# A change to a kernel

A Trainium2 kernel in raw Bass for eight cores. Each change is traced through the code before it is run; then its result is given, and at the end why.

## The inputs

From the reference program:

~~~python
kernel_name = 'mk_hybrid_d2_jaxref_1024_d737d4'
~~~

The reference program's inputs, by name, type and shape, before any split over the cores:

~~~text
L0_attn_a_x: float32 [8, 2048, 1024]
L0_attn_a_W_qkv: float32 [3072, 1024]
L0_attn_a_W_out: float32 [1024, 1024]
L0_attn_a_b_out: float32 [1024]
L0_attn_b_W_q: float32 [1024, 1024]
L0_attn_b_W_k: float32 [1024, 1024]
L0_attn_b_W_v: float32 [1024, 1024]
L0_attn_b_W_o: float32 [1024, 1024]
L0_attn_b_k_lod1: float32 [64, 2048]
L0_attn_b_v_lod1: float32 [64, 2048]
L0_attn_b_k_lod2: float32 [64, 2048]
L0_attn_b_v_lod2: float32 [64, 2048]
L0_ffn_w12: float32 [8, 2048, 1024]
L0_ffn_w3: float32 [8, 1024, 1024]
L0_ffn_shared_w1: float32 [4096, 1024]
L0_ffn_shared_w2: float32 [4096, 1024]
L0_ffn_shared_w3: float32 [1024, 4096]
L0_ffn_router_w: float32 [8, 1024]
L0_ffn_expert_bias: float32 [8]
L1_attn_a_W_DQ: float32 [1024, 32]
L1_attn_a_b_DQ: float32 [32]
L1_attn_a_W_UQ: float32 [32, 1024]
L1_attn_a_b_UQ: float32 [1024]
L1_attn_a_W_DKV: float32 [1024, 32]
L1_attn_a_b_DKV: float32 [32]
L1_attn_a_W_UK: float32 [32, 1024]
L1_attn_a_b_UK: float32 [1024]
L1_attn_a_W_UV: float32 [32, 1024]
L1_attn_a_b_UV: float32 [1024]
L1_attn_a_W_QR: float32 [32, 256]
L1_attn_a_b_QR: float32 [256]
L1_attn_a_W_KR: float32 [1024, 32]
L1_attn_a_b_KR: float32 [32]
L1_attn_a_W_O: float32 [1024, 1024]
L1_attn_a_b_O: float32 [1024]
L1_attn_b_Wq_w: float32 [1024, 1024]
L1_attn_b_Wq_b: float32 [1024]
L1_attn_b_Wk_w: float32 [1024, 1024]
L1_attn_b_Wk_b: float32 [1024]
L1_attn_b_Wv_w: float32 [1024, 1024]
L1_attn_b_Wv_b: float32 [1024]
L1_attn_b_Wo_w: float32 [1024, 1024]
L1_attn_b_Wo_b: float32 [1024]
L1_ffn_ln_gamma: float32 [1024]
L1_ffn_ln_beta: float32 [1024]
L1_ffn_mu: float32 [1024, 16, 16]
L1_ffn_scale: float32 [1]
L1_ffn_w1: float32 [16, 1024, 256]
L1_ffn_b1: float32 [16, 256]
L1_ffn_w2: float32 [16, 256, 1024]
L1_ffn_b2: float32 [16, 1024]
~~~

## The kernel

This version passes the check below. Parts that the changes do not touch are left out, as marked.

~~~python
import numpy as np
import ml_dtypes
from contextlib import ExitStack, contextmanager
import concourse.bass as bass
import concourse.mybir as mybir
from concourse.bass_utils import run_bass_kernel_spmd
F32 = mybir.dt.float32
BF16 = mybir.dt.bfloat16
AF = mybir.ActivationFunctionType
ALU = mybir.AluOpType
AX = mybir.AxisListType
BF = ml_dtypes.bfloat16
D = 1024
N = 2048
NT = N // 128
DC = D // 128
# ... lines 17 to 145 left out
class P:
# ... lines 147 to 155 left out
    def sem(self, name):
# ... lines 157 to 160 left out
    def put(self, eng, fn, inc, wait):
        w = []
        for it in wait:
            if it is None:
                continue
            self.sem(it[0])
            if self.passed[eng].get(it[0], 0) >= it[1]:
                continue
            self.passed[eng][it[0]] = it[1]
            w = [x for x in w if x[0] != it[0]] + [it]
        tok = None
        if inc:
            self.sem(inc)
            self.cnt[inc] += 16 if inc.startswith("D") else 1
            tok = (inc, self.cnt[inc])
        self.q[eng].append((fn, inc, w))
        return tok
    def mm(self, fn, wait=(), inc=True):
        return self.put("tensor", fn, "pe" if inc else None, wait)
    def ve(self, fn, wait=()):
        return self.put("vector", fn, "dve", wait)
    def sc(self, fn, wait=()):
        return self.put("scalar", fn, "act", wait)
    def po(self, fn, wait=()):
        return self.put("gpsimd", fn, "gp", wait)
    def _emit(self, eng, fn, inc, wait):
# ... lines 187 to 192 left out
        return self.put(eng, fn, inc, w + list(wait or []))
    def t(self, fn, wait=None):
        return self._emit("tensor", fn, "pe", wait)
    def v(self, fn, wait=None):
        return self._emit("vector", fn, "dve", wait)
    def s(self, fn, wait=None):
        return self._emit("scalar", fn, "act", wait)
    def g(self, fn, wait=None):
        return self._emit("gpsimd", fn, "gp", wait)
    def dma(self, fn, wait=None, q="sync", sem=None):
        return self._emit(q, fn, sem or ("Dsy" if q == "sync" else "Dgp"), wait)
# ... lines 204 to 207 left out
    def mmgroup(self, entries):
        last = None
        nn = len(entries)
        for i, (fn, w) in enumerate(entries):
            last = self.t(lambda e, fn=fn, i=i: fn(e, i == 0, i == nn - 1), wait=w)
        return last
    def group(self, fns, wait=()):
        nn = len(fns)
        tok = None
        for i, fn in enumerate(fns):
            tok = self.mm(lambda e, fn=fn, i=i: fn(e, i == 0, i == nn - 1),
                          wait if i == 0 else (), inc=(i == nn - 1))
        return tok
    def bar(self, engines=("tensor", "vector", "scalar", "gpsimd")):
        waits = [(s, cc) for s, cc in self.cnt.items() if cc > 0]
        for en in engines:
            self.put(en, None, None, waits)
# ... lines 225 to 228 left out
    def flush(self, blk):
        for en in ENGINES:
# ... lines 231 to 233 left out
            def runner(e, items=items):
                for fn, inc, waits in items:
                    ahead = waits if fn is None else waits[:-1]
# ... lines 237 to 258 left out
def _sbt(nc, name, shape, dt):
    _UNIQ[0] += 1
    return nc.sbuf_tensor(f"{name}_{_UNIQ[0]}", shape, dt)
# ... lines 262 to 264 left out
def make_ctx(nc, es, p, W, io_names):
    c = Ctx()
    c.nc, c.es, c.p, c.W = nc, es, p, W
    c.hbm = {}
    for name, arr in W.items():
        dt = BF16 if arr.dtype == BF else F32
        c.hbm[name] = nc.dram_tensor(name, list(arr.shape), dt, kind="ExternalInput").ap()
    for name, shape, kind in io_names:
        c.hbm[name] = nc.dram_tensor(name, shape, F32, kind=kind).ap()
    sb = lambda nm, sh, dt=F32: es.enter_context(_sbt(nc, "S_" + nm, sh, dt))
    c.sb = sb
    c.xT = [sb(f"xT{i}", [128, N]) for i in range(DC)]
    c.yT = [sb(f"yT{i}", [128, N], BF16) for i in range(DC)]
    c.ident = sb("ident", [128, 128], BF16)
    c.ones_col_bf = sb("ones_col_bf", [128, 1], BF16)
    c.ones_row_bf = sb("ones_row_bf", [1, 128], BF16)
    c.ones_bf = sb("ones_bf", [128, 128], BF16)
# ... lines 282 to 285 left out
    c.epscol = sb("epscol", [128, 1])
    return c
def load_consts(c):
# ... lines 289 to 293 left out
    for nm, dst in (("ident_bf", c.ident), ("ones_col_bf", c.ones_col_bf),
                    ("ones_row_bf", c.ones_row_bf)):
        tok = p.dma(lambda e, nm=nm, dst=dst: e.dma_start(out=dst[:], in_=c.hbm[nm]))
    p.dwait(tok)
    p.barall()
class Bank:
    def __init__(self, ap):
        self.ap = ap
# ... lines 302 to 385 stand in the diff
    for h in range(2):
        tok = c.p.put("gpsimd", lambda e, h=h: e.dma_start(
            out=dst[:, 4 * h:4 * h + 4, :], in_=src[:, 4 * h:4 * h + 4, col0:col0 + cols]),
            sem, wait)
    return tok
def emit_attn(c, cfg):
    p, nc = c.p, c.nc
    causal = cfg["causal"]
    scale = cfg["scale"]
    with scope(c) as ses:
        E = ses.enter_context
# ... lines 397 to 408 left out
        bank = [Bank(ps[:, 512 * i:512 * (i + 1)]) for i in range(8)]
# ... lines 410 to 416 left out
        w_t = {}
        def load_qk(pr, wait=()):
# ... lines 419 to 423 left out
        for j, nm in enumerate(("bq_col", "bk_col", "bout_col")):
# ... lines 425 to 429 left out
        ytok = {}
# ... lines 431 to 433 left out
        proj_banks = [bank[i] for i in (0, 1, 2, 3)]
        def nxt(banks):
            rot[0] += 1
            return banks[rot[0] % len(banks)]
# ... lines 438 to 452 left out
        def qk_block(pr, j, nb, b, wait=()):
            sl = slice(512 * nb, 512 * (nb + 1))
            w = wqk[pr % 2][j]
            for i in range(DC):
                tok = p.mm(lambda e, i=i: e.matmul(
                    b.ap, w[:, i, :], c.yT[i][:, sl], start=(i == 0), stop=(i == DC - 1)),
                    b.free + [ytok[nb][-1], w_t[pr][j]] if i == 0 else (), inc=(i == DC - 1))
                if i < DC - 1:
                    yield
            dst = qa[pr] if j == 0 else kt_[pr % 2]
            s = scale if j == 0 else 1.0
            if cfg.get("bq_col"):
                ev = p.ve(lambda e: e.tensor_scalar(
                    dst[:, sl], b.ap, bcols[:, 8 * j + pr:8 * j + pr + 1], s,
                    ALU.add, ALU.mult), [tok] + b_t + list(wait))
            else:
                ev = p.ve(lambda e: e.tensor_scalar_mul(dst[:, sl], b.ap, s),
                          [tok] + list(wait))
            b.free = [ev]
            qk_t[(pr, j, nb)] = ev
            qk_t[(pr, "mm")] = tok
            yield
# ... lines 475 to 477 left out
        def norm_bound(pr, banks):
            mx = []
            for j in range(2):
                for nb in range(4):
                    sl = slice(512 * nb, 512 * (nb + 1))
                    src = qa[pr] if j == 0 else kt_[pr % 2]
                    sq = p.ve(lambda e, src=src, sl=sl: e.tensor_mul(
# ... lines 485 to 492 left out
            m1 = p.ve(lambda e: e.tensor_reduce(nb_t[:, 0:1], nb_mx[:, 0:4], AX.X, ALU.max), [m])
            m2 = p.ve(lambda e: e.tensor_reduce(nb_t[:, 1:2], nb_mx[:, 4:8], AX.X, ALU.max), [m])
            m3 = p.ve(lambda e: e.tensor_mul(nb_t[:, 2:3], nb_t[:, 0:1], nb_t[:, 1:2]), [m2])
            l1 = p.sc(lambda e: e.activation(nb_t[:, 3:4], nb_t[:, 2:3], AF.Ln), [m3])
            l2 = p.sc(lambda e: e.activation(nb_t[:, 4:5], nb_t[:, 3:4], AF.Exp, scale=0.5),
                      [l1])
            nb_tok[pr] = p.ve(lambda e: e.tensor_scalar(
                nbias[pr % 2][:], nb_t[:, 4:5], -1.0, -2.0, ALU.mult, ALU.add),
                [l2, exp_last.get(pr - 2)])
            yield
        with scope(c) as les:
            L = ln_bufs(c, les.enter_context)
            if cfg.get("bv_row"):
# ... lines 506 to 524 stand in the diff
                    for i in range(DC):
                        sl = slice(512 * nb, 512 * (nb + 1))
                        L.done.append(p.po(lambda e, i=i, sl=sl: e.tensor_add(
                            c.xT[i][:, sl], c.xT[i][:, sl], c.yT[i][:, sl]),
                            [ytok[nb][i]]))
# ... lines 530 to 532 left out
        pt = [E(_sbt(nc, f"apt{i}", [128, 2, 512], BF16)) for i in range(3)]
# ... lines 534 to 541 left out
        for _ in norm_bound(0, fb):
# ... lines 543 to 574 left out
        for pr in range(8):
# ... lines 576 to 662 left out
    c.ytok = dt("mytok", [N, 1024], BF16)
# ... lines 664 to 667 left out
def moe_cast(c, n, wait=()):
    for _ in range(n):
# ... lines 670 to 673 left out
        rows = slice(128 * e8, 128 * e8 + 128)
        c.mw_t = c.p.put("gpsimd", lambda e, u=u, rows=rows: e.dma_start(
            out=c.mw[u][rows, :], in_=c.hbm["moe_u"][u, rows, :]), "Dmc", wait)
def emit_moe(c):
# ... lines 678 to 680 left out
    with scope(c) as ses:
        E = ses.enter_context
# ... lines 683 to 695 left out
        bank = [Bank(ps[:, 512 * i:512 * (i + 1)]) for i in range(8)]
        rot = [0]
        def nxt(banks):
            rot[0] += 1
            return banks[rot[0] % len(banks)]
        s12_t, s3_t = {}, {}
        def load_s12(k, wait=()):
            if k < 32:
                s12_t[k] = p.put("gpsimd", lambda e: e.dma_start(
                    out=sw12[k % 3][:], in_=c.hbm["moe_sw12_p"][k]), f"Dms{k % 3}", wait)
        def load_s3(u, wait=()):
            if u < 8:
                s3_t[u] = p.put("gpsimd", lambda e: e.dma_start(
                    out=sw3[u % 2][:], in_=c.hbm["moe_sw3_p"][u]), f"Dmt{u % 2}", wait)
# ... lines 710 to 715 left out
        for nm, dst in (("m_ltri", tri), ("m_idf", idf), ("m_tokid", tokid)):
            cst = p.put("sync", lambda e, nm=nm, dst=dst: e.dma_start(
                out=dst[:], in_=c.hbm[nm]), "Dmq", ())
        with scope(c) as les:
# ... lines 720 to 725 left out
            sc, sl_, m8, gt, eq, pre, mk, pm, i0, i1, cum, tot = (
# ... lines 727 to 729 left out
            ne, nt8, st = f32("mne", [8]), f32("mnt", [8]), f32("mst", [8])
# ... lines 731 to 735 left out
            for nm, dst in (("m_iota", iot), ("m_thr", thr16), ("m_pcol", pcol)):
                cst = p.put("sync", lambda e, nm=nm, dst=dst: e.dma_start(
                    out=dst[:], in_=c.hbm[nm]), "Dmq", ())
            zt = p.po(lambda e: e.memset(zero[:], 0.0))
            z_t = p.put("sync", lambda e: e.dma_start(
                out=c.slots.rearrange("(p i) two -> p (i two)", p=128), in_=zero[:]),
                "Dmz", [zt])
# ... lines 743 to 758 stand in the diff
                    b = nxt(bank[0:3])
                    tv = b.ap.bitcast(BF16)
                    w = list(b.free)
                    for i in range(DC):
                        mm = p.mm(lambda e, i=i, nt=nt, tv=tv: e.transpose(
# ... lines 764 to 775 left out
            V = lambda fn, w=(): p.ve(fn, w)
# ... lines 777 to 1044 left out
        for _ in range(26):
# ... lines 1046 to 1056 left out
        for _ in sh:
            pass
        p.barall()
def emit_l0b(c):
    p, nc = c.p, c.nc
    SC = 1.0 / 8.0
    with scope(c) as ses:
        E = ses.enter_context
# ... lines 1065 to 1081 left out
        bank = [Bank(ps[:, 512 * i:512 * (i + 1)]) for i in range(8)]
# ... lines 1083 to 1088 left out
        w_t = {}
        wv_t = {}
        def load_qk(pr, wait=()):
            w_t[pr] = [p.put("gpsimd", lambda e, j=j, k=k: e.dma_start(
                out=wqk[pr % 2][j], in_=c.hbm[f"l0b_w{k}_p"][pr]), f"Dw{k}{pr % 2}", wait)
                for j, k in enumerate("qk")]
        def load_v(g, wait=()):
            wv_t[g] = p.put("gpsimd", lambda e: e.dma_start(
                out=wv[g % 2], in_=c.hbm["l0b_wv_p"][g]), f"Dwv{g % 2}", wait)
# ... lines 1098 to 1107 left out
        ytok = {}
        rot = [0]
        def nxt(banks):
            rot[0] += 1
            return banks[rot[0] % len(banks)]
# ... lines 1113 to 1120 left out
        def v_tile(g, nt, b):
# ... lines 1122 to 1128 left out
            ev = p.sc(lambda e: e.activation(vt[g % 2][:, nt, :], b.ap[:, 0:256], AF.Copy),
                      [tok, av_last.get(2 * g - 3)])
            b.free = [ev]
            v_t[g] = ev
            v_mm[g] = tok
# ... lines 1134 to 1147 stand in the diff
            p.put("gpsimd", lambda e: e.dma_start(out=cos2, in_=c.hbm["rope_cos2"]), "Dl0",
                  ln_done + [spill_t])
            rope_t = p.put("gpsimd", lambda e: e.dma_start(out=sin2, in_=c.hbm["rope_sin2"]),
                           "Dl0", ())
            kl_t = p.put("gpsimd", lambda e: e.dma_start(out=kl2, in_=c.hbm["l0b_klod1gT2"]),
                         "Dl1", ())
        pt = [E(_sbt(nc, f"bpt{i}", [128, 2, 512], BF16)) for i in range(3)]
# ... lines 1155 to 1159 left out
        t1 = E(_sbt(nc, "bt1", [128, 512], F32))
# ... lines 1161 to 1167 left out
        def qk_block(pr, j, nb):
            sl = slice(512 * nb, 512 * (nb + 1))
            w = wqk[pr % 2][j]
            b = nxt(fb)
            for i in range(DC):
                tok = p.mm(lambda e, i=i, b=b: e.matmul(
                    b.ap, w[:, i, :], c.yT[i][:, sl], start=(i == 0), stop=(i == DC - 1)),
                    b.free + [ytok[nb][-1], w_t[pr][j]] if i == 0 else (), inc=(i == DC - 1))
                if i < DC - 1:
                    yield 1
            qk_t[(pr, "mm")] = tok
            dst = qa[pr] if j == 0 else kt_[pr % 2]
            s = SC if j == 0 else 1.0
            e1 = p.ve(lambda e, b=b: e.scalar_tensor_tensor(
                hs[:], b.ap, s, sin2[:, sl], ALU.mult, ALU.mult),
                [tok, rope_t, hs_free[0]] + ln_done)
            e2 = p.ve(lambda e, b=b: e.scalar_tensor_tensor(
                t1[:], b.ap, s, cos2[:, sl], ALU.mult, ALU.mult), [t1_free[0]])
            b.free = [e2]
            yield
            b = nxt(fb)
            pm = p.mm(lambda e, b=b: e.matmul(b.ap, pisb[:], hs[:], start=True, stop=True),
                      b.free + [e1, c_t])
            hs_free[0] = pm
            e3 = p.ve(lambda e, b=b: e.tensor_tensor(dst[:, sl], t1[:], b.ap, ALU.add),
                      [pm, e2] + ([s_last.get(pr - 2)] if j == 1 else []))
            b.free = [e3]
            t1_free[0] = e3
            qk_t[(pr, j, nb)] = e3
            yield
# ... lines 1198 to 1357 left out
        for _ in next_pair(0):
# ... lines 1359 to 1376 left out
        for pr in range(8):
# ... lines 1378 to 1485 left out
def emit_l1a(c):
    p, nc = c.p, c.nc
    SC = float(1.0 / np.sqrt(160.0))
    with scope(c) as ses:
        E = ses.enter_context
# ... lines 1491 to 1506 left out
        pt = [E(_sbt(nc, f"lpt{i}", [128, 2, 512], BF16)) for i in range(4)]
# ... lines 1508 to 1517 left out
        bank = [Bank(ps[:, 512 * i:512 * (i + 1)]) for i in range(8)]
        def cast_in(dst, name, sem):
            return p.put("gpsimd", lambda e: e.dma_start(out=dst, in_=c.hbm[name]), sem, ())
# ... lines 1521 to 1533 left out
        def nxt(banks):
            rot[0] += 1
            return banks[rot[0] % len(banks)]
        fb = [bank[6], bank[7]]
        sq_free = [None]
        def norm_max(src, rows, out, banks, wait):
            sq = p.ve(lambda e: e.tensor_mul(sqk[0:rows, :], src, src), wait + [sq_free[0]])
# ... lines 1541 to 1551 left out
        with scope(c) as les:
            L = ln_bufs(c, les.enter_context)
            ytok = {}
            def latents(nb):
                sl = slice(512 * nb, 512 * (nb + 1))
                b = bank[nb % 2]
                tok = p.group([lambda e, st, sp, i=i: e.matmul(
                    b.ap[0:96, :], wc[:, i, :], c.yT[i][:, sl], start=st, stop=sp)
                    for i in range(DC)], b.free + [ytok[nb][-1], wc_t])
                k_t[nb] = p.ve(lambda e: e.tensor_scalar(
                    ka[0:64, sl], b.ap[0:64, :], bc[0:64, 0:1], None, ALU.add),
                    [tok, bc_t, one_t])
                q_t[nb] = p.ve(lambda e: e.tensor_scalar(
                    cq[0:32, sl], b.ap[64:96, :], bc[64:96, 0:1], None, ALU.add), [tok])
                b.free = [q_t[nb]]
                km_t.append(norm_max(ka[0:65, sl], 65, mxk[:, nb:nb + 1],
                                     [bank[2], bank[3]], [k_t[nb]]))
                for j in range(4):
                    kt = 4 * nb + j
                    tb = bank[2 + j % 2]
                    tv = tb.ap.bitcast(BF16)[:, 0:32]
                    tr = p.mm(lambda e, tv=tv, kt=kt: e.transpose(
                        tv, ka[0:32, 128 * kt:128 * (kt + 1)], c.ident[0:32, 0:32]),
                        tb.free + [k_t[nb]])
# ... lines 1576 to 1589 stand in the diff
        nb_t = {}
        qc_free = [None, None]
        s_done = {}
        e_done = {}
        def prep(u):
# ... lines 1595 to 1597 left out
            mt = None
# ... lines 1599 to 1687 left out
        for _ in prep(0):
# ... lines 1689 to 1756 left out
def emit_smoe(c):
    p, nc = c.p, c.nc
    RING = 4
    with scope(c) as ses:
        E = ses.enter_context
        w1r = [E(_sbt(nc, f"sw1{i}", [128, DC, 256], BF16)) for i in range(RING)]
        w2r = [E(_sbt(nc, f"sw2{i}", [128, 2, 1024], BF16)) for i in range(RING)]
        mub = E(_sbt(nc, "smu", [128, DC, 256], BF16))
        gcol = E(_sbt(nc, "sgc", [128, 8], F32))
        bcol = E(_sbt(nc, "sbc", [128, 8], F32))
        scol = E(_sbt(nc, "ssc", [128, 1], F32))
        b1 = E(_sbt(nc, "sb1", [128, 2, 16], F32))
        xnt = E(_sbt(nc, "sxn", [128, NT, 1024], BF16))
        eT = E(_sbt(nc, "seT", [128, 2, N], BF16))
        combT = E(_sbt(nc, "scb", [128, 2, N], BF16))
        rnt = E(_sbt(nc, "srnt", [128, NT], F32))
        mt = E(_sbt(nc, "smt", [128, NT], F32))
        zt = E(_sbt(nc, "szt", [128, NT], F32))
        cx = [E(_sbt(nc, f"scx{i}", [128, 256], F32)) for i in range(2)]
        cn = [E(_sbt(nc, f"scn{i}", [128, 256], BF16)) for i in range(2)]
        one1 = E(_sbt(nc, "sone", [1, 1], F32))
        tiny = E(_sbt(nc, "stiny", [128, 4], F32))
        ps = E(_pst(nc, "sps", [128, 8 * 512], F32))
        bank = [Bank(ps[:, 512 * i:512 * (i + 1)]) for i in range(8)]
# ... lines 1781 to 1796 stand in the diff
        sm_t = p.dma(lambda e: e.dma_start(
            out=scol[:], in_=c.hbm["sm_scale"].broadcast_to([128, 1])))
        one_t = p.ve(lambda e: e.memset(one1[:], 1.0))
        rot = [0]
# ... lines 1801 to 1807 stand in the diff
            rnrep = les.enter_context(_sbt(nc, "srn", [128, 512], F32))
            sqm = [les.enter_context(_sbt(nc, f"ssq{i}", [128, 512], BF16)) for i in range(2)]
            rmu = les.enter_context(_sbt(nc, "srmu", [128, 256], F32))
            sq_free = [None, None]
            ytok = {}
            b = nxt(work)
            for i in range(DC):
                sq = p.ve(lambda e, i=i: e.tensor_mul(sqm[i % 2][:, 0:256], mub[:, i, :],
# ... lines 1816 to 1819 left out
            m1 = p.ve(lambda e, b=b: e.tensor_scalar_max(rmu[:], b.ap[:, 0:256], 1e-24), [mm])
            b.free = [m1]
            l1 = p.sc(lambda e: e.activation(rmu[:], rmu[:], AF.Ln), [m1])
# ... lines 1823 to 1828 left out
            cb_t = {}
            rn_free = [None]
            cx_free = [None, None]
            cn_free = [None, None]
            xn_t = {}
# ... lines 1834 to 1854 stand in the diff
                    w = tb.free + [yt[-1]]
                    for i in range(DC):
                        mm = p.mm(lambda e, i=i, nt=nt, tv=tv: e.transpose(
                            tv[:, 128 * i:128 * (i + 1)],
                            c.yT[i][:, 128 * nt:128 * (nt + 1)], c.ident[:]),
                            w, inc=(i == DC - 1))
                        w = ()
# ... lines 1862 to 1867 stand in the diff
                        b.ap, mub[:, i, 128 * a:128 * (a + 1)], c.yT[i][:, sl],
                        start=st, stop=sp) for i in range(DC)], b.free + [yt[-1], mu_ok])
# ... lines 1870 to 1875 stand in the diff
                    mm = p.mm(lambda e, j=j, b=b: e.matmul(
                        b.ap[:, j:j + 1], rnrep[0:1, 128 * j:128 * (j + 1)], one1[:],
                        start=True, stop=True), w, inc=(j == 3))
                    w = ()
                rt = p.ve(lambda e, b=b: e.tensor_copy(rnt[:, 4 * nb:4 * nb + 4], b.ap[:, 0:4]),
# ... lines 1881 to 1927 stand in the diff
        hb = [E(_sbt(nc, f"shb{i}", [128, 2, 4, 16], F32)) for i in range(2)]
        so = E(_sbt(nc, "sso", [128, 2, 1024], BF16))
        b2 = E(_sbt(nc, "sb2", [128, 1024], F32))
        hz_t = p.po(lambda e: e.memset(hT[:], 0.0), ln_done)
# ... lines 1932 to 1935 left out
        for a in range(2):
            m1 = p.ve(lambda e, a=a: e.tensor_reduce(tiny[:, a:a + 1], eT[:, a, :], AX.X, ALU.max),
# ... lines 1938 to 1940 left out
            ex = p.sc(lambda e, a=a: e.activation(eT[:, a, :], eT[:, a, :], AF.Exp,
                                                  bias=tiny[:, a:a + 1],
                                                  accum_out=tiny[:, 2 + a:3 + a]), [m2])
            rz = p.ve(lambda e, a=a: e.reciprocal(tiny[:, 2 + a:3 + a], tiny[:, 2 + a:3 + a]), [ex])
            nm = p.ve(lambda e, a=a: e.tensor_scalar_mul(eT[:, a, :], eT[:, a, :],
                                                         tiny[:, 2 + a:3 + a]), [rz])
        dt_t = None
        for q in range(4):
            tb = nxt(tsp)
            tv = tb.ap.bitcast(BF16).rearrange("p (n x) -> p n x", n=4)
# ... lines 1951 to 1961 left out
        si_t = None
        for dc in range(DC):
            b = nxt(work)
# ... lines 1965 to 1987 stand in the diff
                        w = []
            h2 = hb[q % 2]
            ad = p.ve(lambda e, q=q, hv=hv, h2=h2: e.tensor_tensor(
                h2[:], hv, b1[:, :, 4 * q:4 * q + 4].unsqueeze(3).broadcast_to([128, 2, 4, 16]),
                ALU.add), [mm, hb_free[q % 2], sm_t])
# ... lines 1993 to 2000 left out
            for n2 in range(2):
                b = sobank[a][n2]
                w = (b.free if q % 2 == 0 else []) + [gl]
                for k in range(4):
                    par, f = k // 2, k % 2
# ... lines 2006 to 2019 stand in the diff
                        w = []
                if q % 2 == 1:
                    so_t[a] = p.ve(lambda e, a=a, n2=n2, b=b: e.tensor_tensor(
                        so[:, a, 512 * n2:512 * (n2 + 1)], b.ap,
                        b2[:, 512 * n2:512 * (n2 + 1)], ALU.add), [mm, b2_t])
# ... lines 2025 to 2034 stand in the diff
            for dc in range(DC):
                b = nxt(ob)
                mm = p.group([lambda e, st, sp, a=a, dc=dc, sl=sl, b=b: e.matmul(
                    b.ap, so[:, a, 128 * dc:128 * (dc + 1)], combT[:, a, sl],
                    start=st, stop=sp) for a in range(2)], b.free + [so_t[0], so_t[1], cb_t[3]])
# ... lines 2040 to 2066 left out
def build_program(W, steps):
    nc = bass.Bass("TRN2", target_bir_lowering=False)
    with ExitStack() as es:
# ... lines 2070 to 2084 left out
        for i in range(DC):
            tok = p.dma(lambda e, i=i: e.dma_start(
                out=c.hbm["xout"][128 * i:128 * (i + 1), :], in_=c.xT[i][:]),
                wait=[("dve", p.cnt.get("dve", 0)), ("act", p.cnt.get("act", 0))])
# ... lines 2089 to 2092 left out
    _ = (inputs["L0_attn_b_v_lod1"], inputs["L0_attn_b_k_lod2"],
         inputs["L0_attn_b_v_lod2"])
# ... lines 2095 to 2106 left out
~~~

## The check

Each version is built for the chip and then run in the instruction-level simulator with its race detector on. The run must end, and the outputs must be finite and agree with the reference within bounds. A version can fail by a data race, a semaphore race, a deadlock, NaN or inf, wrong values, a read of memory that it has not written, or a refusal by the build. The simulator fills memory that was never written with NaN and refuses most reads of bytes that still belong to an earlier tile.

## Change 1, to the kernel above

~~~diff
--- before.py
+++ after.py
@@ -302,84 +302,101 @@
         self.free = []
 def ln_bufs(c, E, double=False):
     L = Ctx()
-    L.xb = [E(_sbt(c.nc, f"nxb{i}", [128, 512], BF16)) for i in range(4)]
-    L.sq = [E(_sbt(c.nc, f"nsq{i}", [128, 512], BF16)) for i in range(4)]
+    L.nb = 2 if double else 4
+    L.xb = [E(_sbt(c.nc, f"nxb{i}", [128, 512], BF16)) for i in range(L.nb)]
+    L.sq = [E(_sbt(c.nc, f"nsq{i}", [128, 512], BF16)) for i in range(L.nb)]
     L.nx = 2 if double else 3
     L.xm = [E(_sbt(c.nc, f"nxm{i}", [128, 512], F32)) for i in range(L.nx)]
-    L.mean = E(_sbt(c.nc, "nmean", [128, 512], F32))
+    L.mean = [E(_sbt(c.nc, f"nmean{i}", [128, 512], F32)) for i in range(2)]
     L.msq = E(_sbt(c.nc, "nmsq", [128, 512], F32))
     L.rs = E(_sbt(c.nc, "nrs", [128, 512], F32))
-    L.var = L.msq if double else L.rs
     L.double = double
-    L.xbfree = [None] * 4
-    L.sqfree = [None] * 4
-    L.xmfree = [None] * 3
-    L.meanfree = None
-    L.msqfree = None
-    L.rsfree = None
-    L.k = 0
-    L.kx = 0
     L.done = []
     return L
-def ln_stats(c, L, nb, bsum, bsq, xtok):
+def ln_blocks(c, L, banks, ytok, gcol=None, bcol=None, gtok=()):
     p = c.p
-    sl = slice(512 * nb, 512 * (nb + 1))
-    for i in range(DC):
-        r = L.k % 4
-        L.k += 1
-        cb = p.ve(lambda e, r=r, i=i: e.tensor_copy(L.xb[r][:], c.xT[i][:, sl]),
-                  [xtok, L.xbfree[r]])
-        sq = p.sc(lambda e, r=r, i=i: e.activation(L.sq[r][:], c.xT[i][:, sl], AF.Square),
-                  [xtok, L.sqfree[r]])
-        L.xbfree[r] = p.mm(lambda e, r=r, i=i: e.matmul(
-            bsum.ap, c.ones_bf[:], L.xb[r][:], start=(i == 0), stop=(i == DC - 1)),
-            [cb] + (bsum.free if i == 0 else []))
-        L.sqfree[r] = p.mm(lambda e, r=r, i=i: e.matmul(
-            bsq.ap, c.ones_bf[:], L.sq[r][:], start=(i == 0), stop=(i == DC - 1)),
-            [sq] + (bsq.free if i == 0 else []))
-        last = (L.xbfree[r], L.sqfree[r])
-    mean = p.ve(lambda e: e.tensor_scalar_mul(L.mean[:], bsum.ap, 1.0 / 1024.0),
-                [last[0], L.meanfree])
-    msq = p.sc(lambda e: e.activation(L.msq[:], L.mean[:], AF.Square), [mean, L.msqfree])
-    var = p.ve(lambda e: e.scalar_tensor_tensor(L.var[:], bsq.ap, 1.0 / 1024.0, L.msq[:],
-                                                ALU.mult, ALU.subtract),
-               [last[1], msq, L.rsfree])
-    bsum.free = [mean]
-    bsq.free = [var]
-    ln = p.sc(lambda e: e.activation(L.rs[:], L.var[:], AF.Ln, bias=c.epscol[:, 0:1]),
-              [var, L.rsfree])
-    rs = p.sc(lambda e: e.activation(L.rs[:], L.rs[:], AF.Exp, scale=-0.5), [ln])
-    if L.double:
-        a = p.ve(lambda e: e.tensor_mul(L.var[:], L.var[:], L.rs[:]), [rs])
-        a = p.ve(lambda e: e.tensor_mul(L.var[:], L.var[:], L.rs[:]), [a])
-        ln = p.sc(lambda e: e.activation(L.var[:], L.var[:], AF.Ln, bias=c.epscol[:, 0:1]), [a])
-        r2 = p.sc(lambda e: e.activation(L.var[:], L.var[:], AF.Exp, scale=-0.5), [ln])
-        rs = p.ve(lambda e: e.tensor_mul(L.rs[:], L.rs[:], L.var[:]), [r2])
-    L.msqfree = rs if L.double else var
-    return mean, rs
-def ln_norm(c, L, nb, stats, ytok, gcol=None, bcol=None, gtok=()):
-    p = c.p
-    mean, rs = stats
-    sl = slice(512 * nb, 512 * (nb + 1))
-    for i in range(DC):
-        r = L.kx % L.nx
-        L.kx += 1
-        sb = p.po(lambda e, r=r, i=i: e.tensor_sub(L.xm[r][:], c.xT[i][:, sl], L.mean[:]),
-                  [mean, L.xmfree[r]])
-        if gcol is None:
-            y = ym = p.ve(lambda e, r=r, i=i: e.tensor_mul(
-                c.yT[i][:, sl], L.xm[r][:], L.rs[:]), [sb, rs])
+    xbf, sqf, xmf = [None] * 4, [None] * 4, [None] * 3
+    mean_t, rs_t, mean_f = {}, {}, [None, None]
+    last_f = [None]
+    def sums(nb):
+        sl = slice(512 * nb, 512 * (nb + 1))
+        bsum, bsq = banks[nb % 2]
+        for i in range(DC):
+            r = i % L.nb
+            cb = p.ve(lambda e, r=r, i=i: e.tensor_copy(L.xb[r][:], c.xT[i][:, sl]), [xbf[r]])
+            sq = p.sc(lambda e, r=r, i=i: e.activation(L.sq[r][:], c.xT[i][:, sl], AF.Square),
+                      [sqf[r]])
+            xbf[r] = p.mm(lambda e, r=r, i=i: e.matmul(
+                bsum.ap, c.ones_bf[:], L.xb[r][:], start=(i == 0), stop=(i == DC - 1)),
+                [cb] + (bsum.free if i == 0 else []))
+            sqf[r] = p.mm(lambda e, r=r, i=i: e.matmul(
+                bsq.ap, c.ones_bf[:], L.sq[r][:], start=(i == 0), stop=(i == DC - 1)),
+                [sq] + (bsq.free if i == 0 else []))
+            m_sum, m_sq = xbf[r], sqf[r]
+            yield
+        m = L.mean[nb % 2]
+        mean = p.ve(lambda e: e.tensor_scalar_mul(m[:], bsum.ap, 1.0 / 1024.0),
+                    [m_sum, mean_f[nb % 2]])
+        mean_t[nb] = mean
+        yield
+        msq = p.sc(lambda e: e.activation(L.msq[:], m[:], AF.Square), [mean, last_f[0]])
+        v = L.msq if L.double else L.rs
+        var = p.ve(lambda e: e.scalar_tensor_tensor(v[:], bsq.ap, 1.0 / 1024.0, L.msq[:],
+                                                    ALU.mult, ALU.subtract),
+                   [m_sq, msq, last_f[0]])
+        bsq.free = [var]
+        yield
+        ln = p.sc(lambda e: e.activation(L.rs[:], v[:], AF.Ln, bias=c.epscol[:, 0:1]),
+                  [var, last_f[0]])
+        if not L.double:
+            rs = p.sc(lambda e: e.activation(bsum.ap, L.rs[:], AF.Exp, scale=-0.5), [ln, mean])
+            last_f[0] = rs
         else:
-            ym = p.ve(lambda e, r=r, i=i: e.tensor_mul(L.xm[r][:], L.xm[r][:], L.rs[:]),
-                      [sb, rs])
-            y = p.sc(lambda e, r=r, i=i: e.activation(
-                c.yT[i][:, sl], L.xm[r][:], AF.Identity, bias=bcol[:, i:i + 1],
-                scale=gcol[:, i:i + 1]), [ym] + list(gtok))
-        L.xmfree[r] = y
-        ytok.append(y)
-    L.meanfree = sb
-    L.rsfree = ym
-    L.done = [sb, y, rs, ym]
+            a = p.sc(lambda e: e.activation(L.rs[:], L.rs[:], AF.Exp, scale=-0.5), [ln])
+            yield
+            a = p.ve(lambda e: e.tensor_mul(L.msq[:], L.msq[:], L.rs[:]), [a])
+            a = p.ve(lambda e: e.tensor_mul(L.msq[:], L.msq[:], L.rs[:]), [a])
+            ln = p.sc(lambda e: e.activation(L.msq[:], L.msq[:], AF.Ln, bias=c.epscol[:, 0:1]),
+                      [a])
+            r2 = p.sc(lambda e: e.activation(L.msq[:], L.msq[:], AF.Exp, scale=-0.5), [ln])
+            yield
+            rs = p.ve(lambda e: e.tensor_mul(bsum.ap, L.rs[:], L.msq[:]), [r2, mean])
+            last_f[0] = rs
+        rs_t[nb] = rs
+        yield
+    kx = 0
+    for _ in sums(0):
+        yield None
+    for nb in range(4):
+        ahead = sums(nb + 1) if nb < 3 else iter(())
+        ytok[nb] = []
+        sl = slice(512 * nb, 512 * (nb + 1))
+        bsum, m = banks[nb % 2][0], L.mean[nb % 2]
+        for i in range(DC):
+            r = kx % L.nx
+            kx += 1
+            sb = p.po(lambda e, r=r, i=i, sl=sl, m=m: e.tensor_sub(
+                L.xm[r][:], c.xT[i][:, sl], m[:]), [mean_t[nb], xmf[r]])
+            if gcol is None:
+                y = ym = p.ve(lambda e, r=r, i=i, sl=sl, bsum=bsum: e.tensor_mul(
+                    c.yT[i][:, sl], L.xm[r][:], bsum.ap), [sb, rs_t[nb]])
+            else:
+                ym = p.ve(lambda e, r=r, bsum=bsum: e.tensor_mul(
+                    L.xm[r][:], L.xm[r][:], bsum.ap), [sb, rs_t[nb]])
+                y = p.sc(lambda e, r=r, i=i, sl=sl: e.activation(
+                    c.yT[i][:, sl], L.xm[r][:], AF.Identity, bias=bcol[:, i:i + 1],
+                    scale=gcol[:, i:i + 1]), [ym] + list(gtok))
+            xmf[r] = y
+            ytok[nb].append(y)
+            next(ahead, None)
+            next(ahead, None)
+            yield None
+        for _ in ahead:
+            pass
+        bsum.free = [ym]
+        mean_f[nb % 2] = sb
+        L.done = [sb, y, rs_t[nb], ym]
+        yield nb
 def load_wide(c, name, dst, col0, cols, sem, wait=()):
     src = c.hbm[name].rearrange("(i p) c -> p i c", p=128)
     tok = None
@@ -506,19 +523,13 @@
                 bv[0] = les.enter_context(_sbt(nc, "abv", [128, 1024], F32))
                 bv[1] = p.dma(lambda e: e.dma_start(
                     out=bv[0][:], in_=c.hbm[cfg["bv_row"]].broadcast_to([128, 1024])))
-            st = {}
-            for nb in range(5):
-                if nb < 4:
-                    st[nb] = ln_stats(c, L, nb, bank[4 + 2 * (nb % 2)], bank[5 + 2 * (nb % 2)],
-                                      None)
-                    ytok[nb] = []
-                    ln_norm(c, L, nb, st[nb], ytok[nb])
-                if nb > 0:
-                    for nt in range(4 * nb - 4, 4 * nb):
+            for nb in ln_blocks(c, L, [(bank[4], bank[5]), (bank[6], bank[7])], ytok):
+                if nb is not None:
+                    for nt in range(4 * nb, 4 * nb + 4):
                         for h in range(2):
                             tok = v_tile(nt, nxt(proj_banks), h)
                     for j in range(2):
-                        for _ in qk_block(0, j, nb - 1, nxt(proj_banks)):
+                        for _ in qk_block(0, j, nb, nxt(proj_banks)):
                             pass
             if cfg["add_y"]:
                 for nb in range(4):
@@ -743,16 +754,11 @@
             ytok = {}
             yst_t = [None, None]
             rb = bank[3]
-            for nb in range(5):
-                if nb < 4:
-                    s = ln_stats(c, L, nb, bank[4 + 2 * (nb % 2)], bank[5 + 2 * (nb % 2)],
-                                 None)
-                    ytok[nb] = []
-                    ln_norm(c, L, nb, s, ytok[nb])
-                if nb == 0:
+            for nb in ln_blocks(c, L, [(bank[4], bank[5]), (bank[6], bank[7])], ytok):
+                if nb is None:
                     continue
-                for nt in range(4 * nb - 4, 4 * nb):
-                    yt = ytok[nb - 1]
+                for nt in range(4 * nb, 4 * nb + 4):
+                    yt = ytok[nb]
                     r_mm = p.group([lambda e, s0, s1, i=i, nt=nt: e.matmul(
                         rb.ap[:, 8 * nt:8 * nt + 8], c.yT[i][:, 128 * nt:128 * (nt + 1)],
                         rsl[:, i, :], start=s0, stop=s1) for i in range(DC)], [yt[-1], r_t])
@@ -1134,14 +1140,9 @@
             yield
         with scope(c) as les:
             L = ln_bufs(c, les.enter_context)
-            for nb in range(5):
-                if nb < 4:
-                    st = ln_stats(c, L, nb, bank[4 + 2 * (nb % 2)], bank[5 + 2 * (nb % 2)],
-                                  None)
-                    ytok[nb] = []
-                    ln_norm(c, L, nb, st, ytok[nb])
-                if nb > 0:
-                    for nt in range(4 * nb - 4, 4 * nb):
+            for nb in ln_blocks(c, L, [(bank[4], bank[5]), (bank[6], bank[7])], ytok):
+                if nb is not None:
+                    for nt in range(4 * nb, 4 * nb + 4):
                         for _ in v_tile(0, nt, nxt(bank[0:4])):
                             pass
             ln_done = list(L.done)
@@ -1576,14 +1577,9 @@
                     v_t.append(p.ve(lambda e, tv=tv, kt=kt: e.tensor_copy(vl[:, kt, :], tv),
                                     [tr]))
                     tb.free = [v_t[-1]]
-            for nb in range(5):
-                if nb < 4:
-                    st = ln_stats(c, L, nb, bank[4 + 2 * (nb % 2)], bank[5 + 2 * (nb % 2)],
-                                  None)
-                    ytok[nb] = []
-                    ln_norm(c, L, nb, st, ytok[nb])
-                if nb > 0:
-                    latents(nb - 1)
+            for nb in ln_blocks(c, L, [(bank[4], bank[5]), (bank[6], bank[7])], ytok):
+                if nb is not None:
+                    latents(nb)
         km = p.ve(lambda e: e.tensor_reduce(mxk[:, 4:5], mxk[:, 0:4], AX.X, ALU.max),
                   km_t[-1:])
         qa_t = {}
@@ -1781,16 +1777,29 @@
         mu_t = p.put("gpsimd", lambda e: e.dma_start(out=mub[:], in_=c.hbm["sm_mu_p"]),
                      "Ds0", ())
         w_t = {}
-        w_free = {}
-        def load_expert(ex):
+        xflat = xnt[:].rearrange("p n x -> p (n x)")
+        w1x, w2x = {}, {}
+        for ex in range(16):
             r = ex % RING
-            w_t[ex] = [
-                p.put("gpsimd", lambda e: e.dma_start(out=w1r[r][:], in_=c.hbm["sm_w1_p"][ex]),
-                      f"Dsw1{r}", w_free.get(ex - RING, ())),
-                p.put("gpsimd", lambda e: e.dma_start(out=w2r[r][:], in_=c.hbm["sm_w2_p"][ex]),
-                      f"Dsw2{r}", ())]
-        for ex in range(RING):
-            load_expert(ex)
+            if ex // RING in (0, 3):
+                a1, a2 = w1r[r][:], w2r[r][:]
+            elif ex // RING == 1:
+                a1 = c.yT[2 * r][:].rearrange("p (i x) -> p i x", i=DC)
+                a2 = c.yT[2 * r + 1][:].rearrange("p (f x) -> p f x", f=2)
+            else:
+                a1 = xflat[:, 4096 * r:4096 * r + 2048].rearrange("p (i x) -> p i x", i=DC)
+                a2 = xflat[:, 4096 * r + 2048:4096 * (r + 1)].rearrange("p (f x) -> p f x", f=2)
+            w1x[ex], w2x[ex] = a1, a2
+        def load_four(q, wait=()):
+            for ex in range(4 * q, 4 * q + 4):
+                r = ex % RING
+                sem = [f"Dsw1{r}", f"Dsw2{r}"] if q in (0, 3) else [f"Dsx{q}{r}"] * 2
+                t1 = p.put("gpsimd", lambda e, ex=ex: e.dma_start(
+                    out=w1x[ex], in_=c.hbm["sm_w1_p"][ex]), sem[0], wait)
+                t2 = p.put("gpsimd", lambda e, ex=ex: e.dma_start(
+                    out=w2x[ex], in_=c.hbm["sm_w2_p"][ex]), sem[1], wait)
+                w_t[ex] = [t1 if q in (0, 3) else t2, t2]
+        load_four(0)
         for nm, dst in (("sm_gamma_col", gcol[:]), ("sm_beta_col", bcol[:]),
                         ("sm_b1_p", b1[:])):
             p.dma(lambda e, nm=nm, dst=dst: e.dma_start(out=dst, in_=c.hbm[nm]))
@@ -1801,7 +1810,7 @@
         def nxt(banks):
             rot[0] += 1
             return banks[rot[0] % len(banks)]
-        work = bank[3:6]
+        work = bank[4:6]
         tsp = bank[6:8]
         with scope(c) as les:
             L = ln_bufs(c, les.enter_context, double=True)
@@ -1834,21 +1843,18 @@
             def route(nb):
                 sl = slice(512 * nb, 512 * (nb + 1))
                 yt = ytok[nb]
-                b = bank[2]
-                w = list(b.free)
-                for i in range(DC):
-                    sq = p.ve(lambda e, i=i: e.tensor_mul(
-                        sqm[i % 2][:], c.yT[i][:, sl], c.yT[i][:, sl]), [yt[i], sq_free[i % 2]])
-                    sq_free[i % 2] = mm = p.mm(lambda e, i=i, b=b: e.matmul(
-                        b.ap, c.ones_bf[:], sqm[i % 2][:], start=(i == 0),
-                        stop=(i == DC - 1)), w + [sq])
-                    w = []
-                m1 = p.ve(lambda e, b=b: e.tensor_scalar_max(rnrep[:], b.ap, 1e-24),
-                          [mm, rn_free[0]])
-                b.free = [m1]
-                l1 = p.sc(lambda e: e.activation(rnrep[:], rnrep[:], AF.Ln), [m1])
-                rn = p.sc(lambda e: e.activation(rnrep[:], rnrep[:], AF.Exp, scale=-0.5), [l1])
+                lb = bank[2]
+                w0 = list(lb.free)
                 for j in range(4):
+                    for i in (2 * j, 2 * j + 1):
+                        sq = p.sc(lambda e, i=i: e.activation(
+                            sqm[i % 2][:], c.yT[i][:, sl], AF.Square), [yt[i], sq_free[i % 2]])
+                        sq_free[i % 2] = mm = p.mm(lambda e, i=i: e.matmul(
+                            lb.ap, c.ones_bf[:], sqm[i % 2][:], start=(i == 0),
+                            stop=(i == DC - 1)), w0 + [sq])
+                        w0 = []
+                    l_mm = mm
+                    yield
                     nt = 4 * nb + j
                     tb = nxt(tsp)
                     tv = tb.ap.bitcast(BF16)
@@ -1862,6 +1868,13 @@
                     xn_t[nt] = p.ve(lambda e, nt=nt, tv=tv: e.tensor_copy(xnt[:, nt, :], tv),
                                     [mm])
                     tb.free = [xn_t[nt]]
+                    yield
+                m1 = p.ve(lambda e: e.tensor_scalar_max(rnrep[:], lb.ap, 1e-24),
+                          [l_mm, rn_free[0]])
+                lb.free = [m1]
+                l1 = p.sc(lambda e: e.activation(rnrep[:], rnrep[:], AF.Ln), [m1])
+                rn = p.sc(lambda e: e.activation(rnrep[:], rnrep[:], AF.Exp, scale=-0.5), [l1])
+                yield
                 for a in range(2):
                     b = nxt(work)
                     mm = p.group([lambda e, st, sp, i=i, a=a, b=b: e.matmul(
@@ -1870,6 +1883,7 @@
                     log_t[(a, nb)] = p.ve(lambda e, a=a, b=b: e.tensor_tensor(
                         eT[:, a, sl], b.ap, rnrep[:], ALU.mult), [mm, rn])
                     b.free = [log_t[(a, nb)]]
+                    yield
                 b = nxt(work)
                 w = b.free + [rn, one_t]
                 for j in range(4):
@@ -1881,47 +1895,64 @@
                           [mm])
                 b.free = [rt]
                 rn_free[0] = mm
+                yield
                 tb = nxt(tsp)
                 tv = tb.ap.bitcast(BF16).rearrange("p (a x) -> p a x", a=2)
                 w2 = list(tb.free)
-                for j in range(4):
-                    nt = 4 * nb + j
-                    b = nxt(work)
-                    mm = p.group([lambda e, st, sp, i=i, nt=nt, b=b: e.matmul(
-                        b.ap[:, 0:256], c.yT[i][:, 128 * nt:128 * (nt + 1)], mub[:, i, :],
-                        start=st, stop=sp) for i in range(DC)], b.free)
-                    mx = p.ve(lambda e, nt=nt, b=b: e.tensor_reduce(
-                        mt[:, nt:nt + 1], b.ap[:, 0:256], AX.X, ALU.max), [mm])
-                    mn = p.ve(lambda e, nt=nt: e.scalar_tensor_tensor(
-                        mt[:, nt:nt + 1], mt[:, nt:nt + 1], -1.0, rnt[:, nt:nt + 1],
-                        ALU.mult, ALU.mult), [mx, rt])
-                    r = nt % 2
-                    ex = p.sc(lambda e, nt=nt, b=b, r=r: e.activation(
-                        cx[r][:], b.ap[:, 0:256], AF.Exp, bias=mt[:, nt:nt + 1],
-                        scale=rnt[:, nt:nt + 1], accum_out=zt[:, nt:nt + 1]),
-                        [mn, cx_free[r]])
-                    b.free = [ex]
-                    rz = p.ve(lambda e, nt=nt: e.reciprocal(zt[:, nt:nt + 1], zt[:, nt:nt + 1]),
-                              [ex])
-                    nm = p.ve(lambda e, nt=nt, r=r: e.tensor_scalar_mul(
-                        cn[r][:], cx[r][:], zt[:, nt:nt + 1]), [rz, cn_free[r]])
-                    cx_free[r] = nm
-                    for a in range(2):
-                        mm = p.mm(lambda e, a=a, j=j, r=r, tv=tv: e.transpose(
-                            tv[:, a, 128 * j:128 * (j + 1)], cn[r][:, 128 * a:128 * (a + 1)],
-                            c.ident[:]), w2 + [nm], inc=(a == 1))
-                        w2 = []
-                    cn_free[r] = mm
-                cb_t[nb] = p.ve(lambda e, tv=tv: e.tensor_copy(combT[:, :, sl], tv), [mm])
+                before = None
+                for j in range(5):
+                    if j < 4:
+                        nt = 4 * nb + j
+                        b = nxt(work)
+                        mm = p.group([lambda e, st, sp, i=i, nt=nt, b=b: e.matmul(
+                            b.ap[:, 0:256], c.yT[i][:, 128 * nt:128 * (nt + 1)], mub[:, i, :],
+                            start=st, stop=sp) for i in range(DC)], b.free)
+                        y_read[0] = mm
+                        mx = p.ve(lambda e, nt=nt, b=b: e.tensor_reduce(
+                            mt[:, nt:nt + 1], b.ap[:, 0:256], AX.X, ALU.max), [mm])
+                        mn = p.ve(lambda e, nt=nt: e.scalar_tensor_tensor(
+                            mt[:, nt:nt + 1], mt[:, nt:nt + 1], -1.0, rnt[:, nt:nt + 1],
+                            ALU.mult, ALU.mult), [mx, rt])
+                        r = nt % 2
+                        ex = p.sc(lambda e, nt=nt, b=b, r=r: e.activation(
+                            cx[r][:], b.ap[:, 0:256], AF.Exp, bias=mt[:, nt:nt + 1],
+                            scale=rnt[:, nt:nt + 1], accum_out=zt[:, nt:nt + 1]),
+                            [mn, cx_free[r]])
+                        b.free = [ex]
+                    if j > 0:
+                        pt, pr, pex = before
+                        rz = p.ve(lambda e, pt=pt: e.reciprocal(
+                            zt[:, pt:pt + 1], zt[:, pt:pt + 1]), [pex])
+                        nm = p.ve(lambda e, pt=pt, pr=pr: e.tensor_scalar_mul(
+                            cn[pr][:], cx[pr][:], zt[:, pt:pt + 1]), [rz, cn_free[pr]])
+                        cx_free[pr] = nm
+                        for a in range(2):
+                            mm = p.mm(lambda e, a=a, j=j - 1, pr=pr: e.transpose(
+                                tv[:, a, 128 * j:128 * (j + 1)],
+                                cn[pr][:, 128 * a:128 * (a + 1)], c.ident[:]),
+                                w2 + [nm], inc=(a == 1))
+                            w2 = []
+                        cn_free[pr] = mm
+                    if j < 4:
+                        before = (nt, r, ex)
+                    yield
+                cb_t[nb] = p.ve(lambda e: e.tensor_copy(combT[:, :, sl], tv), [mm])
                 tb.free = [cb_t[nb]]
-            for nb in range(5):
-                if nb < 4:
-                    st = ln_stats(c, L, nb, bank[0], bank[1], None)
-                    ytok[nb] = []
-                    ln_norm(c, L, nb, st, ytok[nb], gcol, bcol, [sm_t])
-                if nb > 0:
-                    route(nb - 1)
+            y_read = [None]
+            routing = iter(())
+            for nb in ln_blocks(c, L, [(bank[0], bank[1]), (bank[3], bank[1])], ytok, gcol,
+                                bcol, [sm_t]):
+                if nb is None:
+                    for _ in range(3):
+                        next(routing, None)
+                else:
+                    for _ in routing:
+                        pass
+                    routing = route(nb)
+            for _ in routing:
+                pass
             ln_done = L.done + [cb_t[3]]
+            load_four(1, [y_read[0]])
         dtok = E(_sbt(nc, "sdt", [128, NT, 256], BF16))
         siT = E(_sbt(nc, "ssi", [128, DC, 256], BF16))
         hT = E(_sbt(nc, "shT", [128, 2, 8, 4, 16], BF16))
@@ -1965,23 +1996,24 @@
             mm = p.group([lambda e, st, sp, dc=dc, nt=nt, b=b: e.matmul(
                 b.ap[:, 0:256], xnt[:, nt, 128 * dc:128 * (dc + 1)], dtok[:, nt, :],
                 start=st, stop=sp) for nt in range(NT)], b.free + [dt_t, xn_t[15]])
+            si_mm = mm
             si_t = p.ve(lambda e, dc=dc, b=b: e.tensor_copy(siT[:, dc, :], b.ap[:, 0:256]), [mm])
             b.free = [si_t]
         hbank = bank[6:8]
         sobank = [[bank[0], bank[1]], [bank[2], bank[3]]]
         hb_free = [None, None]
         so_t = [None, None]
+        load_four(2, [si_mm])
         for q in range(4):
             b = hbank[q % 2]
             hv = b.ap[:, 0:128].rearrange("p (f x s) -> p f x s", f=2, x=4)
             w = b.free + [si_t]
             for j in range(4):
                 ex = 4 * q + j
-                r = ex % RING
                 for f in range(2):
                     for i in range(DC):
-                        mm = p.mm(lambda e, i=i, j=j, f=f, r=r, ex=ex, hv=hv: e.matmul(
-                            hv[:, f, j, :], w1r[r][:, i, 128 * f:128 * (f + 1)],
+                        mm = p.mm(lambda e, i=i, j=j, f=f, ex=ex, hv=hv: e.matmul(
+                            hv[:, f, j, :], w1x[ex][:, i, 128 * f:128 * (f + 1)],
                             siT[:, i, 16 * ex:16 * (ex + 1)],
                             start=(i == 0), stop=(i == DC - 1)),
                             w + [w_t[ex][0]], inc=(i == DC - 1))
@@ -2006,14 +2038,13 @@
                     for x in range(2):
                         pr = 2 * q + x
                         ex = 2 * pr + par
-                        r = ex % RING
                         rows = 32 * (pr % 4)
-                        mm = p.mm(lambda e, b=b, rows=rows, f=f, pr=pr, par=par, r=r, n2=n2, k=k:
+                        mm = p.mm(lambda e, b=b, rows=rows, f=f, pr=pr, par=par, ex=ex, n2=n2, k=k:
                                   e.matmul(
                                       b.ap[rows:rows + 32, :],
                                       hT[:, f, pr, 2 * par:2 * par + 2, :].rearrange(
                                           "p y s -> p (y s)"),
-                                      w2r[r][:, f, 512 * n2:512 * (n2 + 1)],
+                                      w2x[ex][:, f, 512 * n2:512 * (n2 + 1)],
                                       start=(k == 0), stop=(k == 3),
                                       tile_position=(0, rows)),
                                   w + [w_t[ex][1]], inc=(k == 3 and x == 1))
@@ -2025,10 +2056,8 @@
                     b.free = [so_t[a]]
             if q == 1:
                 b2_t = load_b2(1, [so_t[0]])
-            for j in range(4):
-                w_free[4 * q + j] = [mm]
-            for ex in range(4 * q + RING, min(16, 4 * q + RING + 4)):
-                load_expert(ex)
+            if q == 0:
+                load_four(3, [mm])
         ob = bank[4:8]
         for nb in range(4):
             sl = slice(512 * nb, 512 * (nb + 1))
~~~

### Trace

1. Diff in order.
 - `ln_bufs`: `L.nb` is 2 for double, else 4. `L.mean` becomes two buffers and the `L.var` alias goes.
 - `ln_stats`/`ln_norm` become the generator `ln_blocks`. The reciprocal deviation is written to `bsum.ap` in PSUM.
 - Attention, MoE, l0b and l1a call sites: bank pairs (4,5),(6,7), consumers on `nb`.
 - smoe weights: experts 4-7 go to `c.yT`, 8-11 to `xnt`, 12-15 to the ring; new semaphores `Dsx{q}{r}`.
 - smoe `work` shrinks to `bank[4:6]`; LN pairs are (0,1),(3,1).
 - `route` becomes a generator, with squares on ScalarE and a lagged softmax loop.
 - Expert loops index `w1x`/`w2x`; `load_four(1..3)` replace `w_free`.

2. `ln_bufs` space. Non-double grows by one [128,512] F32, 2 KiB. Double changes by -4 KiB for `xb`/`sq` and +2 KiB for the mean. The totals cannot be formed because most allocations are left out.

3. `sums`, bank reuse. Block 0 uses banks 4,5; `sums(1)` runs inside block 0 on 6,7; `sums(2)` runs inside block 1 on 4,5 again. Could `sums(2)` overwrite the deviation still read in block 0? Its first matmul waits `bsum.free`, which is `[ym]` from block 0's last iteration, assigned before `yield nb` and so before `sums(2)` starts. `bsq.free = [var]` guards the other bank. The last case, `sums(3)` in block 2, waits block 1's `ym`.

4. Exp into `bsum.ap`. VectorE reads the sum in `mean`, then ScalarE writes the same bank with waits `[ln, mean]`. TensorE's last write is behind `m_sum`, on which `mean` waits. `ym` waits `rs_t[nb]`. No two engines touch the bank unordered. The output is fp32, a 4-byte dtype, which the Trainium skill's PSUM page requires of a ScalarE or VectorE write. `ym` has one PSUM input (`bsum.ap`) and one SBUF input, within that page's limit of one.

5. `L.msq` and `L.rs`, single buffers. Non-double: `var` writes `L.rs` after `last_f[0]`, the previous Exp that read it; the next `msq` waits that same token, which follows `ln` and hence `var`. Double: `var` writes `L.msq` in place, `ln` writes `L.rs`, and the final `tensor_mul(bsum.ap, L.rs, L.msq)` becomes `last_f[0]`. The next block's `msq`, `var` and `ln` all wait on it. The same-engine pairs in the chain (`ln` then Exp, `a` then `a`) carry tokens, so no write is read back unwaited.

6. `L.mean[nb % 2]`. Block 2's mean overwrites slot 0; it waits `mean_f[0] = sb`, the last Pool subtraction of block 0. ScalarE's `msq` also read slot 0. VectorE already waited for it in `var` of block 0, earlier on the same queue. The ordering holds.

7. Yield counts. `sums` yields 8+1+1+1 = 11 times, or 13 for double; each block does 16 `next` calls and then `for _ in ahead`. So `mean_t[nb+1]` and `rs_t[nb+1]` exist before block nb+1 uses them; block 0 is primed by `for _ in sums(0)`. Each token is created before it is waited on, so these waits form no cycle.

8. Late binding. Lambdas run at flush. In `sums` the unbound names `bsum`, `bsq`, `m`, `v`, `sl` have one value per generator. In the block loop `sl`, `m`, `bsum`, `r`, `i` are defaults. In `route`, the first transposes bind `tv=tv`; the comb transposes and `cb_t` leave `tv` free, and its final value is the comb view. `lb` and `sl` never change.

9. Non-double call sites. v and qk use banks 0-3; l1a `latents` uses banks 0-3; MoE uses 0-2 and 3. Banks 4-7 belong to LN. `ytok[nb]` is complete when nb is yielded. In `add_y`, Pool rewrites `xT` after `ytok[nb][i]`; that VectorE token follows `rs_t`, and behind it the ScalarE squares, so earlier `xT` readers are done. Consumers of the overlaid L space wait `ln_done` where printed; other aliasers are left out.

10. smoe banks. LN holds 0, 1, 3, `lb` is 2, `work` 4-5, `tsp` 6-7. Bank 1 serves both pairs, and `sums(nb+1)` waits `bsq.free = [var]` of block nb. The open `lb` group (i = 0..7) is interleaved with transposes in `tsp` only, so no `first_mm` clears its bits. `l_mm = mm` is saved before the transposes overwrite `mm`.

11. `route` buffers. `sqm[i % 2]` is now written by ScalarE after `sq_free`, the matmul that read it. Loop j=0: `ex` into `cx[0]`. j=1: `ex` into `cx[1]`, then `nm` for 0. j=2: `ex` waits `cx_free[0]`, set at j=1. j=4: only the tail, with transpose index 3. `cn_free` gates `cn`. A work bank's reader `mx` precedes `ex` through `mn`, and `b.free = [ex]`. The held `tb` meets no other `nxt(tsp)`, since only one route is live: `for _ in routing: pass` drains it before the next. Its 17 yields fit in 24 `next` calls anyway.

12. `load_four(1, [y_read[0]])` over `c.yT`. Elements: 8×256 = 2048 and 2×1024 = 2048, each exactly one `yT` tile; r = 0..3 covers tiles 0-7. Are all `yT` readers finished? `y_read[0]` is the last mub group of `route(3)`, j=3. Transposes and logits are earlier on TensorE, whose matmuls complete in program order. ScalarE squares are behind matmuls that waited on them. LN's ScalarE writes are behind `yt[-1]`. Whether the left-out tail reads `yT` cannot be seen; the printed tail reads `so` and `combT`.

13. `load_four(2, [si_mm])` over `xnt`: 4096·r up to 16384 equals 16×1024. The printed readers are the `siT` groups, and `si_mm` is the last (dc=7). The VectorE writers precede through `xn_t[15]`.

14. Semaphores. `Dsx1r` takes two DMAs, 16 then 32; both entries of `w_t` are t2 = 32. The Trainium skill's DMA page warns that a wait on a shared count can be met by a later DMA's increments; here 32 needs both in full. For q=3, `Dsw1r`/`Dsw2r` go 16 to 32. Could that disturb waits for 16? The load waits `mm` at the end of q=0, whose matmuls cover experts 0-3 for both weights, so those waits are past and the ring is read.

15. Scope exit in smoe. `ln_done = L.done + [cb_t[3]]`: `cb_t[3]` follows all TensorE reads of `sqm`, `rnrep` and L buffers, and the ScalarE and VectorE accesses of `sqm` and `rnrep` in `route(3)`; `sb`, `y`, `rs` and `ym` cover the rest of LN's accesses to the L buffers. `sobank` includes bank 3, whose `free` is block 3's `ym`.

16. Weighing. No fault appears in the printed lines. What remains open is left-out code: the space totals, other uses of `yT` in smoe, and aliasing after the LN scopes. The riskiest new access is the weight DMA into `c.yT`, closed by `load_four(1, [y_read[0]])`. The forecast is that the version would pass.

Verdict before the run: it passes the check (chance of passing: 84 in 100).

### Result

The version passed the check. It also gave the right result on a Trainium2 chip.

## Why change 1 passed

A near version failed with a semaphore race:

~~~text
SemaphoreRace: PE (I-35145) waits for semaphore $142 Dsw10 >= 16, which can be met by Pool (I-34924) (incremented it to 16) and also by Pool (I-35649) (incremented it to 48): on hardware the wait may pass after either.
~~~

From that version to this one:

~~~diff
--- before.py
+++ after.py
@@ -1793,9 +1793,11 @@
         def load_four(q, wait=()):
             for ex in range(4 * q, 4 * q + 4):
-                w_t[ex] = [
-                    p.put("gpsimd", lambda e, ex=ex: e.dma_start(
-                        out=w1x[ex], in_=c.hbm["sm_w1_p"][ex]), f"Dsw1{ex % RING}", wait),
-                    p.put("gpsimd", lambda e, ex=ex: e.dma_start(
-                        out=w2x[ex], in_=c.hbm["sm_w2_p"][ex]), f"Dsw2{ex % RING}", wait)]
+                r = ex % RING
+                sem = [f"Dsw1{r}", f"Dsw2{r}"] if q in (0, 3) else [f"Dsx{q}{r}"] * 2
+                t1 = p.put("gpsimd", lambda e, ex=ex: e.dma_start(
+                    out=w1x[ex], in_=c.hbm["sm_w1_p"][ex]), sem[0], wait)
+                t2 = p.put("gpsimd", lambda e, ex=ex: e.dma_start(
+                    out=w2x[ex], in_=c.hbm["sm_w2_p"][ex]), sem[1], wait)
+                w_t[ex] = [t1 if q in (0, 3) else t2, t2]
         load_four(0)
         for nm, dst in (("sm_gamma_col", gcol[:]), ("sm_beta_col", bcol[:]),
~~~

The new loads could most easily have broken in their semaphores. In the near version every `load_four` batch incremented the same `Dsw1{r}` and `Dsw2{r}`, so `Dsw10` rose to 16, 32, 48 and 64. The message says a PE wait for `Dsw10 >= 16` could be met by I-34924 (to 16) and also by I-35649 (to 48). At 16 for each load, 48 is the third load on `Dsw10`: expert 8's `w1`, in batch 2. `load_four(2, [si_mm])` stands before the expert loop, and `si_mm` orders that load neither after PE's wait for expert 0 nor after the increment to 16 that the wait counts.

The passing version gives batches 1 and 2 their own `Dsx{q}{r}`. Its two DMAs end at 32, and `t1 if q in (0, 3) else t2` makes both waits ask for 32, so neither rests on an ambiguous 16. Batch 3 reuses `Dsw1{r}`/`Dsw2{r}` from 16 to 32, but `load_four(3, [mm])` is issued only at `if q == 0:`, on a matmul behind every PE wait for experts 0 to 3.

The rule is the message's: a wait must not be meetable by an increment that it does not count and that is ordered neither after the wait nor after the increments that it counts. The DMA page gives the related warning about two DMAs sharing one count. Buffer reuse is closed in the printed code by `y_read[0]` for `c.yT` and `si_mm` for `xnt`. The result reports the right output on a chip too.

The trace in hindsight. The forecast was right. Step 14 decided it: it found the separate `Dsx` counts, the wait for 32, and batch 3 gated behind the first experts' matmuls. Step 10 is false where it says the open `lb` group is interleaved "with transposes in `tsp` only". While `route(0)` and `route(1)` run, `ln_blocks` also emits the `sums(2)` and `sums(3)` matmuls; they write banks 0, 1 and 3, so bank 2 is still untouched. Steps 2, 9, 12 and 16 left space, scope aliasing or hidden `yT` readers open because the lines are left out. The pass shows that none of these made this build or run fail.

To carry over. When weight prefetch is moved ahead of the waits on earlier batches, check for each semaphore that every later increment is ordered, for each wait on a smaller count, after that wait or after the increments that it counts, or that the batch has its own semaphore and is waited for at its full total.
